# A change to a kernel

A Trainium2 kernel in raw Bass. Each change is traced through the code before it is run; then its result is given, and at the end why.

## The inputs

From the reference program:

~~~python
kernel_name = 'mk_hybrid_d1_jaxref_r8_e53c9d'
_drawn_inputs = setup_inputs
def setup_inputs(seed: int=0):
    np.random.seed(seed)
    _w = jnp.asarray
    def _L0_attn_a_setup():
        import jax, jax.numpy as jnp
        import numpy as np
        EPS = 1e-12
        key = jax.random.key(seed)
        k1, k2 = jax.random.split(key)
        b, n, d = (4, 512, 128)
        x = jax.random.normal(k1, (b, n, d), dtype=jnp.float32)
        W_qkva = jax.random.normal(k2, (3 * d, d), dtype=jnp.float32) * 0.02
        gamma = jnp.ones((d,), dtype=jnp.float32)
        return {'x': x, 'W_qkva': W_qkva, 'gamma': gamma}
    _L0_attn_a_in = _L0_attn_a_setup()
    def _L0_attn_b_setup():
        import jax, jax.numpy as jnp
        import numpy as np
        B, S, D, H = (4, 512, 128, 16)
        HD = D // H
        EPS = 1e-06
        def _feature_map(t):
            return jax.nn.elu(t) + 1.0
        key = jax.random.key(seed)
        ks = jax.random.split(key, 5)
        scale = 0.02
        return {'x': jax.random.normal(ks[0], (B, S, D), dtype=jnp.float32), 'wq': jax.random.normal(ks[1], (D, D), dtype=jnp.float32) * scale, 'wk': jax.random.normal(ks[2], (D, D), dtype=jnp.float32) * scale, 'wv': jax.random.normal(ks[3], (D, D), dtype=jnp.float32) * scale, 'wo': jax.random.normal(ks[4], (D, D), dtype=jnp.float32) * scale}
    _L0_attn_b_in = _L0_attn_b_setup()
    def _L0_ffn_setup():
        import jax, jax.numpy as jnp
        import numpy as np
        D_MODEL, HIDDEN, N_EXPERTS, TOP_K = (128, 256, 8, 2)
        RMS_EPS = 1e-06
        key = jax.random.key(seed)
        ks = jax.random.split(key, 6)
        B, S = (4, 256)
        return {'x': jax.random.normal(ks[0], (B, S, D_MODEL), jnp.float32), 'norm_weight': jnp.ones((D_MODEL,), jnp.float32), 'gate_w': jax.random.normal(ks[1], (N_EXPERTS, D_MODEL), jnp.float32) * 0.02, 'w1': jax.random.normal(ks[2], (N_EXPERTS, HIDDEN, D_MODEL), jnp.float32) * 0.02, 'b1': jnp.zeros((N_EXPERTS, HIDDEN), jnp.float32), 'w2': jax.random.normal(ks[3], (N_EXPERTS, D_MODEL, HIDDEN), jnp.float32) * 0.02, 'b2': jnp.zeros((N_EXPERTS, D_MODEL), jnp.float32)}
    _L0_ffn_in = _L0_ffn_setup()
    _d = {'L0_attn_a_x': _L0_attn_a_in['x'], 'L0_attn_a_W_qkva': _L0_attn_a_in['W_qkva'], 'L0_attn_a_gamma': _L0_attn_a_in['gamma'], 'L0_attn_b_wq': _L0_attn_b_in['wq'], 'L0_attn_b_wk': _L0_attn_b_in['wk'], 'L0_attn_b_wv': _L0_attn_b_in['wv'], 'L0_attn_b_wo': _L0_attn_b_in['wo'], 'L0_ffn_norm_weight': _L0_ffn_in['norm_weight'], 'L0_ffn_gate_w': _L0_ffn_in['gate_w'], 'L0_ffn_w1': _L0_ffn_in['w1'], 'L0_ffn_b1': _L0_ffn_in['b1'], 'L0_ffn_w2': _L0_ffn_in['w2'], 'L0_ffn_b2': _L0_ffn_in['b2']}
    _x0 = _d['L0_attn_a_x']
    _d['L0_attn_a_x'] = jax.random.normal(jax.random.fold_in(jax.random.key(seed), 1), (32, 256, 128), dtype=_x0.dtype)
    del _x0
    return _d
def setup_inputs(seed=0):
    import zlib
    import numpy as np
    out = dict(_drawn_inputs(seed))
    spreads = {'L0_attn_a_gamma': (1.0, 0.6),
     'L0_ffn_norm_weight': (1.0, 0.584),
     'L0_ffn_b1': (0.0, 0.765),
     'L0_ffn_b2': (0.0, 0.1)}
    factors = {'L0_attn_b_wq': 8.0, 'L0_attn_b_wk': 8.0, 'L0_attn_b_wv': 8.0, 'L0_attn_b_wo': 8.0}
    for name, (base, spread) in spreads.items():
        noise = np.random.default_rng([zlib.crc32(name.encode()), seed]).standard_normal(out[name].shape)
        drawn = base * np.exp(spread * noise) if base else spread * noise
        out[name] = jnp.asarray(drawn.astype(out[name].dtype))
    for name, factor in factors.items():
        out[name] = (out[name] * factor).astype(out[name].dtype)
    return out
~~~

## The kernel

This version passes the check below. Parts that the changes do not touch are left out, as marked.

~~~python
from contextlib import ExitStack
import concourse.bass as bass
from concourse import mybir
F32 = mybir.dt.float32
BF16 = mybir.dt.bfloat16
I32 = mybir.dt.int32
U32 = mybir.dt.uint32
ALU = mybir.AluOpType
ACT = mybir.ActivationFunctionType
X = mybir.AxisListType.X
P = 128
HEADS, HD = 16, 8
LN_EPS = 1e-5
# ... lines 14 to 31 stand in the diff
    if not isinstance(value, int) or value > 0:
        eng.wait_ge(sem, value)
def build_hybrid(nc, x_in, w_qkva, gamma, b_wq, b_wk, b_wv, b_wo, norm_w, gate_w, w1, b1, w2, b2, x_out, stages=4):
    B, S, D = x_in.shape
    E, HID, _ = w1.shape
# ... lines 37 to 42 stand in the diff
    E_UNROLL = 8
    AHEAD = 6
    E_STEPS = -(-((2 * HT * P + E * (SLOTS - 1)) // SLOTS) // E_UNROLL) * E_UNROLL
    ROWS = E_STEPS * SLOTS
    SUB = SLOTS // P
    W1C = HID + HC
    SCALE = float(D) ** 0.5
    assert D == P and S == 2 * P and HEADS * HD == D and SLOTS == 2 * P
    x_tiles = x_in.rearrange("b (t p) d -> p (b t) d", p=P)
    out_tiles = x_out.rearrange("b (t p) d -> p (b t) d", p=P)
    tok_rows = [nc.dram_tensor(f"tok_rows{h}", [ROWS, D], F32).ap() for h in range(HALVES)]
    exp_rows = [nc.dram_tensor(f"exp_rows{h}", [ROWS, D], F32).ap() for h in range(HALVES)]
    with ExitStack() as ctx:
        def sb(name, shape, dt=F32):
            return ctx.enter_context(nc.sbuf_tensor(name, shape, dt))
        def sem(name):
            return ctx.enter_context(nc.semaphore(name))
        ps = ctx.enter_context(nc.psum_tensor("ps", [P, 8, 512], F32))
        x = sb("x", [P, TILES, D])
        ident = sb("ident", [P, P])
        before = sb("before", [P, P], BF16)
# ... lines 64 to 80 left out
        nw = sb("nw", [P, 1])
# ... lines 82 to 91 stand in the diff
        yq = sb("yq", [P, 2, QUAD * P])
        t_rows = sb("t_rows", [P, HALVES, HT, D])
        got = sb("got", [P, 2, HT, D])
        logits = sb("logits", [P, HT, E])
        r_a = sb("r_a", [P, HT, E])
# ... lines 97 to 99 left out
        picked = sb("picked", [P, HT, E], BF16)
        tile_tot = sb("tile_tot", [P, E, HT])
        tile_inc = sb("tile_inc", [P, E, HT])
# ... lines 103 to 106 left out
        prob = sb("prob", [P, 2, HALVES, HT])
# ... lines 108 to 111 left out
        slot = sb("slot", [P, 2, HALVES, HT], U32)
# ... lines 113 to 117 left out
        w1s = sb("w1s", [P, 2, W1C])
# ... lines 119 to 125 stand in the diff
        zc = sb("zc", [P, S])
# ... lines 127 to 134 left out
        kx = ts[:, :, :, :].rearrange("p (b g) s d -> p b g (s d)", b=2)
# ... lines 136 to 141 stand in the diff
        wT_done = sem("wT_done")
# ... lines 143 to 150 stand in the diff
            sem(f"g_{n}") for n in ("t", "tT_psum", "tT", "mm", "logits", "res"))
        r_diff, r_exp, r_picked, r_rank, r_slots = (sem(f"r_{n}") for n in ("diff", "exp", "picked", "rank", "slots"))
# ... lines 153 to 159 stand in the diff
            sem(f"e_{n}") for n in ("tT_psum", "tT", "w1", "h_psum", "h", "o_psum", "o"))
        (b_norm, b_xnT_psum, b_xnT_ok, b_qkv, b_expd, b_feat, b_qz, b_den, b_rec, b_recx, b_kt_psum, b_kt, b_st_psum,
         b_st, b_rT, b_q, b_qx, b_v, b_sc, b_masked, b_o_psum, b_o, b_y, b_added) = (sem(f"b_{n}") for n in (
             "norm", "xnT_psum", "xnT_ok", "qkv", "expd", "feat", "qz", "den", "rec", "recx", "kt_psum", "kt", "st_psum",
# ... lines 164 to 169 stand in the diff
            per = 16 // E_UNROLL
# ... lines 171 to 174 left out
        def scores_of(h):
            return t_rows[:, h, :, :].rearrange("p (t g k) d -> p t g k d", t=2, g=4)
        def tile_of(buf, i):
            return buf[:, bass.ds(i, 1), :].rearrange("p a d -> p (a d)")
# ... lines 179 to 182 left out
        def _(sp):
# ... lines 184 to 191 left out
            def experts(call, h):
# ... lines 193 to 200 left out
                def store(m, k):
                    sp.wait_ge(e_o, n0 + m + 1)
                    sp.dma_start(exp_rows[h][bass.ds(m * SLOTS, SLOTS), :].rearrange("(p s) d -> p s d", s=SUB),
                                 o_sb[:, k, :, :]).then_inc(e_stored[k], 16)
                def step(m, k):
                    if not isinstance(m, int) or m + AHEAD < E_STEPS:
                        load(m + AHEAD, (k + AHEAD) % E_UNROLL)
                    store(m, k)
# ... lines 209 to 211 left out
            if stages >= 2:
                for rnd in range(stages // 2):
# ... lines 214 to 224 stand in the diff
            def link(ins):
                links[0] += 1
                ins.then_inc(pchain, 1)
                pool.wait_ge(pchain, links[0])
            nc.gpsimd.memset(got[:, 0, 0:16, :], 0.0).then_inc(zero_tile, 1)
# ... lines 230 to 261 left out
            nc.gpsimd.tensor_tensor(head_pick[:, :], head_pick[:, :], hs4[:, 3, :], ALU.add).then_inc(consts, 1)
# ... lines 263 to 268 left out
            def scatter(call, h):
                pool.wait_ge(r_slots, call + 1)
# ... lines 271 to 274 left out
                                                t_rows[:, h, t, :], None).then_inc(scattered[h], 16)
# ... lines 276 to 287 stand in the diff
                for h in range(HALVES):
                    gather(rnd * HALVES + h, h)
        @block.tensor
        def _(pe):
# ... lines 292 to 327 left out
                def step(i, b):
                    if not isinstance(i, int) or i + 1 < A_STEPS:
                        turn(i + 1, 1 - b)
                    project(i, b)
                    if not is_at(i, 0):
                        back(i - 1, 1 - b)
# ... lines 334 to 336 left out
            def gates(call):
# ... lines 338 to 357 left out
                pe.wait_ge(r_picked, call + 1)
                cols = picked[:, :, :].rearrange("p t e -> p (t e)")
                nc.tensor.matmul(ps[:, 6, 0:HT * E], before[:, :], cols, start=True, stop=True)
                nc.tensor.matmul(ps[:, 7, 0:HT * E], ones[:, :], cols, start=True, stop=True).then_inc(r_rank, 1)
            def experts(call, h):
                n0 = call * E_STEPS
                def turn(m, k):
                    pe.wait_ge(e_loaded[k], rounds(call, m, k) + 16)
# ... lines 366 to 386 left out
                def step(m, k):
                    if not isinstance(m, int) or m + 1 < E_STEPS:
                        turn(m + 1, (k + 1) % E_UNROLL)
                    up(m, k % 2)
                    if not is_at(m, 0):
                        down(m - 1, (k + 1) % 2)
# ... lines 393 to 463 left out
                def step(n, b):
                    more = not isinstance(n, int) or n + 1 < B_STEPS
                    score(n, b, 0, 0)
                    score(n, b, 0, 1)
                    if more:
                        turn(n + 1, 1 - b)
                    score(n, b, 0, 2)
                    score(n, b, 0, 3)
                    if more:
                        project(n + 1, 1 - b)
                    if not is_at(n, 0):
                        back(n - 1, 1 - b)
                    for g in range(4):
                        score(n, b, 1, g)
                    weigh(n, b, 0)
                    if more:
                        denominators(n + 1, 1 - b)
                        states(n + 1, 1 - b)
                    weigh(n, b, 1)
# ... lines 483 to 500 left out
        def _(act):
# ... lines 502 to 512 left out
            act.dma_start(b2_all[:, :, :], b2.rearrange("(a e) d -> a e d", a=1).to_broadcast([P, E, D])).then_inc(w_loaded, 16)
            act.wait_ge(w_loaded, 16 * LOADS)
            act.wait_ge(wT_psum, 1)
            for n in range(4):
                for k in range(2):
                    nc.scalar.activation(w1T[:, 2 * n + k, 0:HID], ps[:, n, k * HID:(k + 1) * HID], ACT.Copy,
                                         scale=nw[:, 0:1])
# ... lines 520 to 523 left out
            nc.scalar.activation(wa[:, :, :].rearrange("p c e -> p (c e)"), ps[:, 0, 0:3 * P], ACT.Copy, scale=gam[:, 0:1])
# ... lines 525 to 547 stand in the diff
                run_steps(act, A_STEPS, 2, step)
            def gates(call):
                n0 = call * G_STEPS
                if call < HALVES:
                    act.wait_ge(a_mm, 3 * A_STEPS * (call + 1))
                for i in range(G_STEPS + 1):
                    b = i % 2
                    if i < G_STEPS:
                        act.wait_ge(g_tT_psum, n0 + i + 1)
                        wait(act, g_mm, n0 + i - 1)
                        nc.scalar.copy(xnT[:, b, :], ps[:, b, :]).then_inc(g_tT, 1)
                    if i:
                        j = i - 1
# ... lines 561 to 570 stand in the diff
                n0 = call * E_STEPS
                def feed(m, b):
                    act.wait_ge(e_tT_psum, n0 + m + 1)
                    wait(act, e_h_psum, n0 + m - 1)
                    nc.scalar.copy(tT[:, b, :], ps[:, b, 0:SLOTS]).then_inc(e_tT, 1)
# ... lines 576 to 581 stand in the diff
                        feed(m + 1, 1 - b)
                    act.wait_ge(e_h_psum, n0 + m + 1)
                    wait(act, e_o_psum, n0 + m - 1)
                    for c in range(HC):
# ... lines 586 to 596 stand in the diff
                    nc.scalar.copy(b_xnT[:, :], ps[:, 0, 0:S]).then_inc(b_xnT_ok, 1)
# ... lines 598 to 629 left out
                def step(n, b):
                    more = not isinstance(n, int) or n + 1 < B_STEPS
# ... lines 632 to 637 stand in the diff
                        split(n + 1, 1 - b)
# ... lines 639 to 661 stand in the diff
                        act.wait_ge(r_slots, rnd * HALVES + h + 1)
                        experts(rnd * HALVES + h, h)
        @block.vector
        def _(dve):
            links = [0]
            def link(ins):
# ... lines 668 to 729 stand in the diff
# ... lines 730 to 735 left out
                    nc.vector.tensor_tensor(yq[:, b, :], yq[:, b, :], ps[:, 2 + b, :], ALU.mult).then_inc(a_yq, 1)
                def add(i):
# ... lines 738 to 742 left out
# ... lines 743 to 755 stand in the diff
            def gates(call, h):
# ... lines 757 to 762 stand in the diff
                        last = normalise(tile_of(t_rows[:, h, :, :], i * QUAD + t), h * HT + i * QUAD + t)
                    last.then_inc(g_t, 1)
                route(call, h)
            def route(call, h):
                V = nc.vector
                tiles = [P, HT, E]
# ... lines 769 to 771 left out
                dve.wait_ge(g_logits, (call + 1) * G_STEPS)
                if call == 0:
                    dve.wait_ge(consts, ALL_CONSTS)
                wait(dve, r_rank, call)
                for src, m, pick in ((logits, m1, pick1), (r_b, m2, pick2)):
# ... lines 777 to 781 left out
                    link(V.tensor_tensor(r_a[:, :, :], r_a[:, :, :], descb, ALU.mult))
                    link(V.tensor_reduce(mi[:, :], r_a[:, :, :], X, ALU.max))
                    link(V.tensor_tensor(pick[:, :, :], per_tile(mi[:, :]), descb, ALU.is_equal))
                V.tensor_tensor(picked[:, :, :], pick1[:, :, :], pick2[:, :, :], ALU.add).then_inc(r_picked, 1)
                wait(dve, combined, call - 1)
                V.tensor_tensor(m2[:, :], m2[:, :], m1[:, :], ALU.subtract).then_inc(r_diff, 1)
                dve.wait_ge(r_exp, call + 1)
                link(V.tensor_scalar(m1[:, :], ex[:, :], 1.0, None, ALU.add))
                link(V.reciprocal(prob[:, 0, h, :], m1[:, :]))
                link(V.tensor_tensor(prob[:, 1, h, :], prob[:, 0, h, :], ex[:, :], ALU.mult))
                dve.wait_ge(r_rank, call + 1)
                te = "p (t e) -> p t e"
                link(V.tensor_copy(tile_tot[:, :, :], ps[:, 7, 0:HT * E].rearrange("p (t e) -> p e t", e=E)))
                flat = "p e t -> p (e t)"
                link(V.tensor_tensor_scan(tile_inc[:, :, :].rearrange(flat), not_first[:, :, :].rearrange(flat),
                                          tile_tot[:, :, :].rearrange(flat), 0.0, ALU.mult, ALU.add))
                link(V.tensor_scalar(cnt_i[:, :], tile_inc[:, :, HT - 1], float(SLOTS - 1), None, ALU.add))
# ... lines 799 to 801 left out
                link(V.tensor_tensor(base[:, :], ends[:, :], cnt_f[:, :], ALU.subtract))
                link(V.tensor_tensor(tile_inc[:, :, :], tile_inc[:, :, :], tile_tot[:, :, :], ALU.subtract))
                link(V.tensor_tensor(tile_inc[:, :, :], tile_inc[:, :, :],
                                     base[:, :].rearrange("p (e a) -> p e a", a=1).to_broadcast([P, E, HT]), ALU.add))
                link(V.tensor_tensor(r_a[:, :, :], ps[:, 6, 0:HT * E].rearrange(te, e=E),
                                     tile_inc[:, :, :].rearrange("p e t -> p t e"), ALU.add))
                for k, pick in enumerate((pick1, pick2)):
                    link(V.tensor_tensor(r_b[:, :, :], r_a[:, :, :], pick[:, :, :], ALU.mult))
                    link(V.tensor_reduce(mi[:, :], r_b[:, :, :], X, ALU.add))
                    link(V.tensor_copy(slot[:, k, h, :], mi[:, :]))
# ... lines 812 to 816 left out
                V.tensor_scalar(step_exp[:, h, :], step_e[:, :], float(E - 1), None, ALU.min).then_inc(r_slots, 1)
            def experts(call, h):
                n0 = call * E_STEPS
                def step(m, k):
                    dve.wait_ge(e_o_psum, n0 + m + 1)
                    wait(dve, e_stored[k], rounds(call, m, k))
                    e = dve.value_load(step_exp[0:1, h, bass.ds(m, 1)], min_val=0, max_val=E - 1)
# ... lines 824 to 856 stand in the diff
# ... lines 857 to 866 left out
                    nc.vector.tensor_tensor(qz[:, :], zc[:, :], qk[:, b, 0, :], ALU.mult).then_inc(b_qz, 1)
# ... lines 868 to 873 left out
                def middle(m, b):
# ... lines 875 to 881 left out
                    nc.vector.tensor_tensor(state[:, b, 0:P], ps[:, 2, S + 2 * HEADS:S + 2 * HEADS + P], head_diag[:, :],
                                            ALU.mult).then_inc(b_st, 1)
                    dve.wait_ge(b_rT, n0 + m + 1)
                    nc.vector.tensor_tensor(qk[:, b, 0, :], qk[:, b, 0, :], ps[:, 0, 0:S], ALU.mult).then_inc(b_q, 1)
                def add(n):
                    dve.wait_ge(b_y, n0 + n + 1)
                    xs = x[:, bass.ds(t0 + n * 2, 2), :]
                    nc.vector.tensor_tensor(xs, xs, ps[:, 7, S:2 * S].rearrange("p (t d) -> p t d", d=D), ALU.add
                                            ).then_inc(b_added, 1)
                    dve.wait_ge(b_added, n0 + n + 1)
                    for t in range(2):
                        tile_stats(t0 + n * 2 + t)
                def step(n, b):
# ... lines 895 to 902 stand in the diff
                        features(n + 1, 1 - b)
                    if not is_at(n, 0):
                        add(n - 1)
                    for g in range(4):
# ... lines 907 to 951 stand in the diff
# ... lines 952 to 966 left out
~~~

## The check

Each version is built for the chip and then run in the instruction-level simulator with its race detector on. The run must end, and the outputs must be finite and agree with the reference within bounds. A version can fail by a data race, a semaphore race, a deadlock, NaN or inf, wrong values, a read of memory that it has not written, or a refusal by the build. The simulator fills memory that was never written with NaN and refuses most reads of bytes that still belong to an earlier tile. The race detector takes semaphore waits and drains, with what follows from them, as order. Queue order serves between TensorE's matmuls and transposes, except in the row-tile case below; on another engine it does not order a compute instruction's write after an earlier compute instruction's read, whatever the distance. It also counts as data races, when nothing orders them, two engines on one PSUM bank and 32-partition quadrant, reads included; two matmuls from different row tiles of one tiling mode into one bank and quadrant; and two Pool instructions in which different Q7 cores both read or both write the same 16 partitions, the cores being counted from each operand's start partition. A wait on an engine's compute instruction covers its earlier compute instructions. Most reads of SBUF or PSUM bytes last written under another tensor's name are refused, padding included.

## Change 1, to the kernel above

~~~diff
--- before.py
+++ after.py
@@ -14,18 +14,22 @@
 A_EPS = 1e-12
 RMS_EPS = 1e-6
 B_EPS = 1e-6
+PARTS = 2
 HALVES = 2
 QUAD = 4
 SLOTS = 256
 BIG = 3.0e38
-def run_steps(eng, steps, unroll, body):
-    for m in range(unroll):
-        body(m, m)
-    with eng.Fori(1, steps // unroll - 1) as n:
+def straight(lo, hi, unroll, body):
+    for m in range(lo, hi):
+        body(m, m % unroll)
+def looped(eng, lo, hi, unroll, body):
+    with eng.Fori(lo // unroll, hi // unroll) as n:
         for j in range(unroll):
             body(n * unroll + j, j)
-    for m in range(steps - unroll, steps):
-        body(m, m % unroll)
+def run_steps(eng, steps, unroll, body):
+    straight(0, unroll, unroll, body)
+    looped(eng, unroll, steps - unroll, unroll, body)
+    straight(steps - unroll, steps, unroll, body)
 def is_at(step, n):
     return isinstance(step, int) and step == n
 def wait(eng, sem, value):
@@ -37,6 +41,9 @@
     HC = HID // P
     TILES = B * S // P
     HT = TILES // HALVES
+    PT = HT // PARTS
+    CHUNKS = HT // QUAD
+    PART_CHUNKS = PT // QUAD
     A_STEPS = HT // QUAD
     B_STEPS = HT * P // S
     G_STEPS = HT // QUAD
@@ -82,10 +89,11 @@
         stats = sb("stats", [P, TILES, 6])
         mean = sb("mean", [P, TILES])
         var = sb("var", [P, TILES])
-        rstd = sb("rstd", [P, TILES])
+        n_scale = sb("n_scale", [P, TILES])
+        n_bias = sb("n_bias", [P, TILES])
         res_scale = sb("res_scale", [P, TILES])
         res_bias = sb("res_bias", [P, TILES])
-        sv = sb("sv", [P, 6, HT])
+        sv = sb("sv", [P, 6, 2 * HT])
         xn = sb("xn", [P, 2, QUAD, D])
         xnT = sb("xnT", [P, 2, QUAD * P])
         gate = sb("gate", [P, 2, QUAD * P])
@@ -119,7 +127,7 @@
         hT = sb("hT", [P, 2, HC, SLOTS])
         o_sb = sb("o_sb", [P, E_UNROLL, SUB, D])
         VW = HEADS // 4 * (P + HD)
-        b_xn = sb("b_xn", [P, 2, 2, D])
+        b_xn = xn
         b_xnT = sb("b_xnT", [P, S])
         b_exp = sb("b_exp", [P, 2 * S])
         qk = sb("qk", [P, 2, 2, S])
@@ -136,6 +144,7 @@
         state = gate
         oT = yq
         x_loaded = [sem(f"x_loaded{n}") for n in range(HALVES)]
+        scaled_a, scaled_f, scaled_b = (sem(f"scaled_{n}") for n in "afb")
         w_loaded = sem("w_loaded")
         consts = sem("consts")
         wT_psum = sem("wT_psum")
@@ -143,8 +152,6 @@
         chain = sem("chain")
         pchain = sem("pchain")
         first_bn = sem("first_bn")
-        ve_ready = sem("ve_ready")
-        sqrt_ready = sem("sqrt_ready")
         a_xn, a_xnT_psum, a_xnT, a_mm, a_gate, a_scan, a_yq, a_back, a_added = (
             sem(f"a_{n}") for n in ("xn", "xnT_psum", "xnT", "mm", "gate", "scan", "yq", "back", "added"))
         g_t, g_tT_psum, g_tT, g_mm, g_logits, g_res = (
@@ -153,7 +160,7 @@
         zeroed = [sem(f"zeroed{h}") for h in range(HALVES)]
         zero_tile = sem("zero_tile")
         scattered = [sem(f"scattered{h}") for h in range(HALVES)]
-        gathered = [sem(f"gathered{h}") for h in range(HALVES)]
+        gathered = [[sem(f"gathered{h}_{q}") for q in range(PARTS)] for h in range(HALVES)]
         e_loaded = [sem(f"e_loaded{k}") for k in range(E_UNROLL)]
         e_stored = [sem(f"e_stored{k}") for k in range(E_UNROLL)]
         e_tT_psum, e_tT, e_w1, e_h_psum, e_h, e_o_psum, e_o = (
@@ -164,6 +171,7 @@
              "st", "rT", "q", "qx", "v", "sc", "masked", "o_psum", "o", "y", "added"))
         b_clip, b_keys, b_eps, b_kx = (sem(f"b_{n}") for n in ("clip", "keys", "eps", "kx"))
         vx_zero = sem("vx_zero")
+        first_added = sem("first_added")
         combined = sem("combined")
         stored = sem("stored")
         def rounds(call, m, k):
@@ -214,11 +222,11 @@
                     for h in range(HALVES):
                         experts(rnd * HALVES + h, h)
             for h in range(HALVES):
-                sp.wait_ge(combined, (stages // 2 - 1) * HALVES + h + 1)
-                if stages == 3:
-                    sp.wait_ge(b_added, 2 * B_STEPS)
-                sp.dma_start(out_tiles[:, h * HT:(h + 1) * HT, :], x[:, h * HT:(h + 1) * HT, :]).then_inc(stored, 16)
-            sp.wait_ge(stored, 16 * HALVES)
+                for q in range(PARTS):
+                    sp.wait_ge(combined, (HALVES + h) * CHUNKS + (q + 1) * PART_CHUNKS)
+                    tiles = slice(h * HT + q * PT, h * HT + (q + 1) * PT)
+                    sp.dma_start(out_tiles[:, tiles, :], x[:, tiles, :]).then_inc(stored, 16)
+            sp.wait_ge(stored, 16 * HALVES * PARTS)
         @block.gpsimd
         def _(pool):
             links = [0]
@@ -276,12 +284,13 @@
             def gather(call, h):
                 for k in range(E_UNROLL):
                     pool.wait_ge(e_stored[k], 16 * (E_STEPS // E_UNROLL) * (call + 1))
-                wait(pool, combined, call)
-                for t in range(HT):
-                    for k in range(2):
-                        pool.indirect_dma_start(got[:, k, t, :], None, exp_rows[h],
-                                                bass.IndirectOffsetOnAxis(ap=slot[:, k, h, t:t + 1], axis=0)
-                                                ).then_inc(gathered[h], 16)
+                for q in range(PARTS):
+                    wait(pool, combined, (call - 1) * CHUNKS + (q + 1) * PART_CHUNKS)
+                    for t in range(q * PT, (q + 1) * PT):
+                        for k in range(2):
+                            pool.indirect_dma_start(got[:, k, t, :], None, exp_rows[h],
+                                                    bass.IndirectOffsetOnAxis(ap=slot[:, k, h, t:t + 1], axis=0)
+                                                    ).then_inc(gathered[h][q], 16)
             for rnd in range(stages // 2):
                 for h in range(HALVES):
                     scatter(rnd * HALVES + h, h)
@@ -525,23 +534,31 @@
             nc.scalar.activation(gT[:, :], ps[:, 0, 3 * P:3 * P + E], ACT.Copy, scale=nw[:, 0:1])
             nc.scalar.copy(w1T[:, :, HID:W1C], ps[:, 0, 3 * P + E:3 * P + E + E * HC].rearrange("p (e c) -> p e c", c=HC)
                            ).then_inc(wT_done, 1)
-            sqrts = [0]
-            def root(src, dst):
-                sqrts[0] += 1
-                act.wait_ge(ve_ready, sqrts[0])
-                nc.scalar.activation(dst, src, ACT.Sqrt).then_inc(sqrt_ready, 1)
+            def normalise(dst, t):
+                return nc.scalar.activation(dst, tile_of(x, t), ACT.Identity, bias=n_bias[:, bass.ds(t, 1)],
+                                            scale=n_scale[:, bass.ds(t, 1)])
             def layer_a(h):
                 n0 = h * A_STEPS
                 def copy_xnT(i, b):
                     act.wait_ge(a_xnT_psum, n0 + i + 1)
                     wait(act, a_mm, 3 * (n0 + i - 1))
                     nc.scalar.copy(xnT[:, b, :], ps[:, 0, :]).then_inc(a_xnT, 1)
+                def norm(i, b):
+                    wait(act, a_xnT_psum, n0 + i - 1)
+                    for t in range(QUAD):
+                        last = normalise(xn[:, b, t, :], h * HT + i * QUAD + t)
+                    last.then_inc(a_xn, 1)
                 def step(i, b):
                     if not isinstance(i, int) or i + 1 < A_STEPS:
                         copy_xnT(i + 1, 1 - b)
                     act.wait_ge(a_mm, (n0 + i) * 3 + 1)
                     wait(act, a_scan, n0 + i - 1)
                     nc.scalar.activation(gate[:, b, :], ps[:, 6 + b, :], ACT.Sigmoid).then_inc(a_gate, 1)
+                    if not isinstance(i, int) or i + 2 < A_STEPS:
+                        norm(i + 2, b)
+                act.wait_ge(scaled_a, h + 1)
+                norm(0, 0)
+                norm(1, 1)
                 if h and stages >= 2:
                     act.wait_ge(g_mm, h * G_STEPS)
                 copy_xnT(0, 0)
@@ -561,10 +578,6 @@
                         act.wait_ge(g_mm, n0 + j + 1)
                         nc.scalar.copy(logits[:, j * QUAD:(j + 1) * QUAD, :].rearrange("p t e -> p (t e)"),
                                        ps[:, 2 + j % 2, 0:QUAD * E]).then_inc(g_logits, 1)
-                        for t in range(call % HALVES * HT + j * QUAD, call % HALVES * HT + (j + 1) * QUAD):
-                            last = nc.scalar.activation(x[:, t, :], x[:, t, :], ACT.Identity, bias=res_bias[:, t:t + 1],
-                                                        scale=res_scale[:, t:t + 1])
-                        last.then_inc(g_res, 1)
                 act.wait_ge(r_diff, call + 1)
                 nc.scalar.activation(ex[:, :], m2[:, :], ACT.Exp).then_inc(r_exp, 1)
             def experts(call, h):
@@ -576,6 +589,10 @@
                     e = act.value_load(step_exp[0:1, h, bass.ds(m, 1)], min_val=0, max_val=E - 1)
                     wait(act, e_h, n0 + m - 1)
                     nc.scalar.copy(w1s[:, b, :], tile_of(w1T, e)).then_inc(e_w1, 1)
+                def residual(m):
+                    t = h * HT + m
+                    nc.scalar.activation(tile_of(x, t), tile_of(x, t), ACT.Identity, bias=res_bias[:, bass.ds(t, 1)],
+                                         scale=res_scale[:, bass.ds(t, 1)]).then_inc(g_res, 1)
                 def step(m, k):
                     b = k % 2
                     if not isinstance(m, int) or m + 1 < E_STEPS:
@@ -586,11 +603,20 @@
                         last = nc.scalar.activation(hT[:, b, c, :], ps[:, 2 + b, c * SLOTS:(c + 1) * SLOTS], ACT.Gelu,
                                                     bias=w1s[:, b, HID + c:HID + c + 1])
                     last.then_inc(e_h, 1)
+                def step_and_residual(m, k):
+                    step(m, k)
+                    residual(m)
                 feed(0, 0)
-                run_steps(act, E_STEPS, E_UNROLL, step)
+                straight(0, E_UNROLL, E_UNROLL, step_and_residual)
+                looped(act, E_UNROLL, HT, E_UNROLL, step_and_residual)
+                straight(HT, E_STEPS, E_UNROLL, step)
             def layer_b(h):
-                scores = scores_of(h)
                 n0 = h * B_STEPS
+                def norm(m, b):
+                    wait(act, b_xnT_psum, n0 + m - 1)
+                    for t in range(2):
+                        last = normalise(b_xn[:, b, t, :], h * HT + 2 * m + t)
+                    last.then_inc(b_norm, 1)
                 def front(m, b):
                     act.wait_ge(b_xnT_psum, n0 + m + 1)
                     wait(act, b_qkv, n0 + m)
@@ -632,6 +658,8 @@
                     if more:
                         front(n + 1, 1 - b)
                     out(n, b, 0)
+                    if not isinstance(n, int) or n + 2 < B_STEPS:
+                        norm(n + 2, b)
                     if more:
                         middle(n + 1, 1 - b)
                         split_keys(n + 1, 1 - b)
@@ -639,23 +667,27 @@
                     out(n, b, 1)
                 if h == 0:
                     act.wait_ge(vx_zero, 1)
+                act.wait_ge(scaled_b, 1 if h == 0 else 3)
+                norm(0, 0)
+                norm(1, 1)
                 front(0, 0)
                 middle(0, 0)
                 split_keys(0, 0)
                 split(0, 0)
-                run_steps(act, B_STEPS, 2, step)
+                early = PT // 2 - 2
+                straight(0, 2, 2, step)
+                looped(act, 2, early, 2, step)
+                if h == 0:
+                    act.wait_ge(scaled_b, 2)
+                looped(act, early, B_STEPS - 2, 2, step)
+                straight(B_STEPS - 2, B_STEPS, 2, step)
             for rnd in range(2):
                 for h in range(HALVES):
                     if rnd == 0:
-                        root(sv[:, 0, :], sv[:, 1, :])
-                        root(sv[:, 0, :], sv[:, 3, :])
                         layer_a(h)
                     elif stages >= 3:
-                        root(sv[:, 0, :], sv[:, 1, :])
                         layer_b(h)
                     if rnd * 2 + 2 <= stages:
-                        root(sv[:, 0, :], sv[:, 1, :])
-                        root(sv[:, 0, :], sv[:, 3, :])
                         gates(rnd * HALVES + h)
                 for h in range(HALVES):
                     if rnd * 2 + 2 <= stages:
@@ -668,62 +700,63 @@
                 links[0] += 1
                 ins.then_inc(chain, 1)
                 dve.wait_ge(chain, links[0])
-            sqrts = [0]
-            def inv_root(dst, scratch, n):
-                v, r = sv[:, 0, :], sv[:, n, :]
-                sqrts[0] += 1
-                dve.wait_ge(sqrt_ready, sqrts[0])
-                link(nc.vector.reciprocal(r, r))
-                link(nc.vector.tensor_tensor(sv[:, 4, :], r, r, ALU.mult))
-                link(nc.vector.tensor_tensor(sv[:, 4, :], sv[:, 4, :], v, ALU.mult))
-                link(nc.vector.tensor_scalar(sv[:, 4, :], sv[:, 4, :], -0.5, 1.5, ALU.mult, ALU.add))
-                link(nc.vector.tensor_tensor(dst, r, sv[:, 4, :], ALU.mult))
-            def moments(h):
-                sl = slice(h * HT, (h + 1) * HT)
+            def inv_roots(cols):
+                v, r, w = (sv[:, k, 0:cols] for k in (0, 1, 2))
+                link(nc.vector.tensor_scalar(r.bitcast(I32), v.bitcast(I32), -0.5, float(0x5f3759df), ALU.mult, ALU.add))
+                for _ in range(3):
+                    link(nc.vector.tensor_tensor(w, r, r, ALU.mult))
+                    link(nc.vector.scalar_tensor_tensor(out=w, in0=w, scalar=-0.5, in1=v, op0=ALU.mult, op1=ALU.mult))
+                    link(nc.vector.scalar_tensor_tensor(out=r, in0=w, scalar=1.5, in1=r, op0=ALU.add, op1=ALU.mult))
+            def moments(t0, n):
+                sl = slice(t0, t0 + n)
                 me, qe, mo, qo = (stats[:, sl, k] for k in (1, 2, 4, 5))
-                link(nc.vector.tensor_tensor(sv[:, 0, :], me, mo, ALU.subtract))
-                link(nc.vector.tensor_tensor(sv[:, 0, :], sv[:, 0, :], sv[:, 0, :], ALU.mult))
-                link(nc.vector.tensor_scalar(sv[:, 0, :], sv[:, 0, :], 0.25, None, ALU.mult))
-                link(nc.vector.tensor_tensor(sv[:, 1, :], qe, qo, ALU.add))
-                link(nc.vector.scalar_tensor_tensor(out=var[:, sl], in0=sv[:, 1, :], scalar=1.0 / D, in1=sv[:, 0, :],
-                                                    op0=ALU.mult, op1=ALU.add))
-                link(nc.vector.tensor_tensor(sv[:, 1, :], me, mo, ALU.add))
-                link(nc.vector.tensor_scalar(mean[:, sl], sv[:, 1, :], 0.5, None, ALU.mult))
-                nc.vector.tensor_scalar(sv[:, 0, :], var[:, sl], LN_EPS, None, ALU.add).then_inc(ve_ready, 1)
-                inv_root(rstd[:, sl], sv, 1)
-            def scale_a(h):
-                sl = slice(h * HT, (h + 1) * HT)
-                link(nc.vector.tensor_tensor(sv[:, 0, :], rstd[:, sl], rstd[:, sl], ALU.mult))
-                link(nc.vector.tensor_tensor(sv[:, 0, :], sv[:, 0, :], var[:, sl], ALU.mult))
-                link(nc.vector.tensor_scalar(sv[:, 0, :], sv[:, 0, :], float(D), A_EPS * A_EPS, ALU.mult, ALU.max))
-                nc.vector.tensor_copy(sv[:, 2, :], sv[:, 0, :]).then_inc(ve_ready, 1)
-                inv_root(sv[:, 2, :], sv, 3)
-                link(nc.vector.tensor_scalar(sv[:, 2, :], sv[:, 2, :], SCALE, None, ALU.mult))
-                link(nc.vector.tensor_tensor(rstd[:, sl], rstd[:, sl], sv[:, 2, :], ALU.mult))
-            def scale_f(h):
-                sl = slice(h * HT, (h + 1) * HT)
-                nc.vector.tensor_scalar(res_scale[:, sl], rstd[:, sl], 1.0, None, ALU.add)
-                nc.vector.scalar_tensor_tensor(out=res_bias[:, sl], in0=mean[:, sl], scalar=-1.0, in1=rstd[:, sl],
-                                               op0=ALU.mult, op1=ALU.mult)
-                link(nc.vector.tensor_tensor(sv[:, 0, :], rstd[:, sl], rstd[:, sl], ALU.mult))
-                link(nc.vector.tensor_tensor(sv[:, 0, :], sv[:, 0, :], var[:, sl], ALU.mult))
-                link(nc.vector.tensor_scalar(sv[:, 0, :], sv[:, 0, :], RMS_EPS, None, ALU.add))
-                nc.vector.tensor_copy(sv[:, 2, :], sv[:, 0, :]).then_inc(ve_ready, 1)
-                inv_root(sv[:, 2, :], sv, 3)
-                link(nc.vector.tensor_tensor(rstd[:, sl], rstd[:, sl], sv[:, 2, :], ALU.mult))
+                d, q, m = (sv[:, k, 0:n] for k in (0, 1, 2))
+                nc.vector.tensor_tensor(d, me, mo, ALU.subtract)
+                nc.vector.tensor_tensor(q, qe, qo, ALU.add)
+                link(nc.vector.tensor_tensor(m, me, mo, ALU.add))
+                nc.vector.tensor_scalar(mean[:, sl], m, 0.5, None, ALU.mult)
+                link(nc.vector.scalar_tensor_tensor(out=d, in0=d, scalar=0.25, in1=d, op0=ALU.mult, op1=ALU.mult))
+                link(nc.vector.scalar_tensor_tensor(out=var[:, sl], in0=q, scalar=1.0 / D, in1=d, op0=ALU.mult,
+                                                    op1=ALU.add))
+            def set_bias(t0, n, dst, scale):
+                return nc.vector.scalar_tensor_tensor(out=dst[:, t0:t0 + n], in0=mean[:, t0:t0 + n], scalar=-1.0,
+                                                      in1=scale, op0=ALU.mult, op1=ALU.mult)
+            def scale_a(t0, n, nth):
+                sl = slice(t0, t0 + n)
+                moments(t0, n)
+                link(nc.vector.tensor_scalar(sv[:, 0, 0:n], var[:, sl], LN_EPS, A_EPS * A_EPS / D, ALU.add, ALU.mult))
+                link(nc.vector.tensor_tensor(sv[:, 0, 0:n], sv[:, 0, 0:n], var[:, sl], ALU.max))
+                inv_roots(n)
+                nc.vector.tensor_copy(n_scale[:, sl], sv[:, 1, 0:n])
+                set_bias(t0, n, n_bias, sv[:, 1, 0:n]).then_inc(scaled_a, 1)
+                dve.wait_ge(scaled_a, nth)
+            def scale_b(t0, n, nth):
+                sl = slice(t0, t0 + n)
+                moments(t0, n)
+                link(nc.vector.tensor_scalar(sv[:, 0, 0:n], var[:, sl], LN_EPS, None, ALU.add))
+                inv_roots(n)
+                nc.vector.tensor_copy(n_scale[:, sl], sv[:, 1, 0:n])
+                set_bias(t0, n, n_bias, sv[:, 1, 0:n]).then_inc(scaled_b, 1)
+                dve.wait_ge(scaled_b, nth)
+            def scale_f(t0, n, nth):
+                sl = slice(t0, t0 + n)
+                moments(t0, n)
+                link(nc.vector.tensor_scalar(sv[:, 0, 0:n], var[:, sl], LN_EPS, None, ALU.add))
+                link(nc.vector.scalar_tensor_tensor(out=sv[:, 0, n:2 * n], in0=sv[:, 0, 0:n], scalar=RMS_EPS,
+                                                    in1=var[:, sl], op0=ALU.mult, op1=ALU.add))
+                inv_roots(2 * n)
+                nc.vector.tensor_scalar(res_scale[:, sl], sv[:, 1, 0:n], 1.0, None, ALU.add)
+                set_bias(t0, n, res_bias, sv[:, 1, 0:n])
+                nc.vector.tensor_copy(n_scale[:, sl], sv[:, 1, n:2 * n]).then_inc(scaled_f, 1)
+                dve.wait_ge(scaled_f, nth)
             def normalise(dst, t):
-                return nc.vector.tensor_scalar(dst, tile_of(x, t), mean[:, bass.ds(t, 1)], rstd[:, bass.ds(t, 1)],
+                return nc.vector.tensor_scalar(dst, tile_of(x, t), mean[:, bass.ds(t, 1)], n_scale[:, bass.ds(t, 1)],
                                                ALU.subtract, ALU.mult)
             def tile_stats(t):
                 return nc.vector.bn_stats(tile_of(stats, t), tile_of(x, t))
             def layer_a(h):
                 n0 = h * A_STEPS
                 t0 = h * HT
-                def norm(i, b):
-                    wait(dve, a_xnT_psum, n0 + i - 1)
-                    for t in range(QUAD):
-                        last = normalise(xn[:, b, t, :], t0 + i * QUAD + t)
-                    last.then_inc(a_xn, 1)
                 def scan(i, b):
                     dve.wait_ge(a_gate, n0 + i + 1)
                     dve.wait_ge(a_mm, (n0 + i) * 3 + 3)
@@ -743,13 +776,14 @@
                     for t in range(QUAD):
                         tile_stats(t0 + i * QUAD + t)
                 def step(i, b):
-                    if not isinstance(i, int) or i + 2 < A_STEPS:
-                        norm(i + 2, b)
                     scan(i, b)
+                    if h == 0:
+                        for t in range(QUAD):
+                            tile_stats(HT + i * QUAD + t)
                     if not is_at(i, 0):
                         add(i - 1)
-                norm(0, 0)
-                norm(1, 1)
+                if h == 0:
+                    dve.wait_ge(x_loaded[1], 16)
                 run_steps(dve, A_STEPS, 2, step)
                 add(A_STEPS - 1)
                 link(nc.vector.tensor_copy(sv[:, 4, 0:1], sv[:, 5, 0:1]))
@@ -757,6 +791,7 @@
                 n0 = call * G_STEPS
                 if call == 0:
                     dve.wait_ge(wT_psum, 2)
+                dve.wait_ge(scaled_f, call + 1)
                 wait(dve, scattered[h], 16 * 2 * HT * (call // HALVES))
                 with dve.Fori(0, G_STEPS) as i:
                     for t in range(QUAD):
@@ -824,33 +859,47 @@
                     nc.vector.tensor_tensor(o_sb[:, k, :, :], ps[:, 4 + k % 2, 0:SLOTS].rearrange("p (s d) -> p s d", d=D),
                                             b2_all[:, bass.ds(e, 1), :].to_broadcast([P, SUB, D]), ALU.add
                                             ).then_inc(e_o, 1)
-                run_steps(dve, E_STEPS, E_UNROLL, step)
-            def combine(call, h):
-                dve.wait_ge(gathered[h], 16 * 2 * HT * (call // HALVES + 1))
-                dve.wait_ge(g_res, (call + 1) * G_STEPS)
-                for k in range(2):
-                    with dve.Fori(0, HT // 4) as i:
-                        for j in range(4):
-                            t = i * 4 + j
-                            xt = tile_of(x, h * HT + t)
-                            last = nc.vector.scalar_tensor_tensor(out=xt, in0=tile_of(got[:, k, :, :], t),
-                                                                  scalar=prob[:, k, h, bass.ds(t, 1)], in1=xt,
-                                                                  op0=ALU.mult, op1=ALU.add)
-                    link(nc.vector.tensor_copy(sv[:, 4, 0:1], sv[:, 5, 0:1]))
-                with dve.Fori(0, HT // 4) as i:
-                    for j in range(4):
-                        tile_stats(h * HT + i * 4 + j)
-                nc.vector.tensor_copy(sv[:, 4, 0:1], sv[:, 5, 0:1]).then_inc(combined, 1)
-                dve.wait_ge(combined, call + 1)
+                if h == 0:
+                    run_steps(dve, E_STEPS, E_UNROLL, step)
+                else:
+                    def step_and_combine(m, k):
+                        step(m, k)
+                        if k % 2:
+                            combine(call - 1, (m - first) // 2)
+                    first = E_STEPS - 2 * E_UNROLL
+                    straight(0, E_UNROLL, E_UNROLL, step)
+                    looped(dve, E_UNROLL, first, E_UNROLL, step)
+                    straight(first, first + E_UNROLL, E_UNROLL, step_and_combine)
+                    if call < HALVES:
+                        link(nc.vector.tensor_copy(sv[:, 4, 0:1], sv[:, 5, 0:1]))
+                        scale_b(0, PT, 1)
+                    straight(first + E_UNROLL, E_STEPS, E_UNROLL, step)
+            def wait_gathered(call, q):
+                dve.wait_ge(gathered[call % HALVES][q], 16 * 2 * PT * (call // HALVES + 1))
+            def combine(call, c):
+                h = call % HALVES
+                n = call * CHUNKS + c
+                if is_at(c, 0):
+                    wait_gathered(call, 0)
+                    dve.wait_ge(g_res, (call + 1) * HT)
+                if is_at(c, PART_CHUNKS):
+                    wait_gathered(call, 1)
+                for k, done in enumerate((first_added, combined)):
+                    for j in range(QUAD):
+                        t = c * QUAD + j
+                        xt = tile_of(x, h * HT + t)
+                        last = nc.vector.scalar_tensor_tensor(out=xt, in0=tile_of(got[:, k, :, :], t),
+                                                              scalar=prob[:, k, h, bass.ds(t, 1)], in1=xt,
+                                                              op0=ALU.mult, op1=ALU.add)
+                    last.then_inc(done, 1)
+                    dve.wait_ge(done, n + 1)
+                if call < HALVES:
+                    for j in range(QUAD):
+                        tile_stats(h * HT + c * QUAD + j)
             def layer_b(h):
                 scores = scores_of(h)
                 n0 = h * B_STEPS
                 t0 = h * HT
-                def norm(m, b):
-                    wait(dve, b_xnT_psum, n0 + m - 1)
-                    for t in range(2):
-                        last = normalise(b_xn[:, b, t, :], t0 + 2 * m + t)
-                    last.then_inc(b_norm, 1)
                 def features(m, b):
                     dve.wait_ge(b_expd, n0 + m + 1)
                     wait(dve, b_o_psum, 2 * (n0 + m) - 2)
@@ -895,8 +944,6 @@
                     more = not isinstance(n, int) or n + 1 < B_STEPS
                     mask(n, b, 0, 0)
                     mask(n, b, 0, 1)
-                    if not isinstance(n, int) or n + 2 < B_STEPS:
-                        norm(n + 2, b)
                     mask(n, b, 0, 2)
                     mask(n, b, 0, 3)
                     if more:
@@ -907,45 +954,53 @@
                         mask(n, b, 1, g)
                     if more:
                         middle(n + 1, 1 - b)
-                norm(0, 0)
-                norm(1, 1)
                 features(0, 0)
                 middle(0, 0)
-                run_steps(dve, B_STEPS, 2, step)
+                if h == 0:
+                    def step_and_second_part(n, b):
+                        step(n, b)
+                        combine(0, n + PART_CHUNKS)
+                    def step_and_second_half(n, b):
+                        step(n, b)
+                        combine(1, n - (B_STEPS - CHUNKS))
+                    straight(0, PART_CHUNKS, 2, step_and_second_part)
+                    link(nc.vector.tensor_copy(sv[:, 4, 0:1], sv[:, 5, 0:1]))
+                    scale_b(PT, PT, 2)
+                    looped(dve, PART_CHUNKS, B_STEPS - CHUNKS, 2, step)
+                    wait_gathered(1, 0)
+                    wait_gathered(1, 1)
+                    dve.wait_ge(g_res, 2 * HT)
+                    looped(dve, B_STEPS - CHUNKS, B_STEPS - 2, 2, step_and_second_half)
+                    straight(B_STEPS - 2, B_STEPS, 2, step_and_second_half)
+                else:
+                    run_steps(dve, B_STEPS, 2, step)
                 add(B_STEPS - 1)
                 link(nc.vector.tensor_copy(sv[:, 4, 0:1], sv[:, 5, 0:1]))
             dve.wait_ge(consts, ALL_CONSTS)
             nc.vector.memset(vx[:, :, :, :], 0.0).then_inc(vx_zero, 1)
-            for h in range(HALVES):
-                dve.wait_ge(x_loaded[h], 16)
-                with dve.Fori(0, HT // 4) as i:
-                    for j in range(4):
-                        tile_stats(h * HT + i * 4 + j)
-                link(nc.vector.tensor_copy(sv[:, 4, 0:1], sv[:, 5, 0:1]))
+            dve.wait_ge(x_loaded[0], 16)
+            with dve.Fori(0, CHUNKS) as i:
+                for j in range(QUAD):
+                    tile_stats(i * QUAD + j)
+            link(nc.vector.tensor_copy(sv[:, 4, 0:1], sv[:, 5, 0:1]))
+            scale_a(0, HT, 1)
             for rnd in range(2):
                 for h in range(HALVES):
                     if rnd == 0:
-                        moments(h)
-                        scale_a(h)
                         layer_a(h)
-                    elif stages >= 3:
-                        combine(h, h)
-                        moments(h)
+                        if h == 0:
+                            scale_a(HT, HT, 2)
+                    else:
                         layer_b(h)
-                    if rnd * 2 + 2 <= stages:
-                        moments(h)
-                        scale_f(h)
-                        gates(rnd * HALVES + h, h)
+                        if h == 0:
+                            scale_b(HT, HT, 3)
+                    scale_f(h * HT, HT, rnd * HALVES + h + 1)
+                    gates(rnd * HALVES + h, h)
                 for h in range(HALVES):
-                    if rnd * 2 + 2 <= stages:
-                        experts(rnd * HALVES + h, h)
-                if rnd * 2 + 2 <= stages < rnd * 2 + 3:
-                    for h in range(HALVES):
-                        combine(rnd * HALVES + h, h)
-            if stages == 1:
-                link(nc.vector.tensor_copy(sv[:, 4, 0:1], sv[:, 5, 0:1]))
-                nc.vector.tensor_copy(sv[:, 4, 0:1], sv[:, 5, 0:1]).then_inc(combined, 1)
-                dve.wait_ge(combined, call + 1)
+                    experts(rnd * HALVES + h, h)
+            for call, c0 in ((HALVES, PART_CHUNKS), (HALVES + 1, 0)):
+                for c in range(c0, CHUNKS):
+                    combine(call, c)
 _INS = ['L0_attn_a_x', 'L0_attn_a_W_qkva', 'L0_attn_a_gamma', 'L0_attn_b_wq', 'L0_attn_b_wk', 'L0_attn_b_wv',
         'L0_attn_b_wo', 'L0_ffn_norm_weight', 'L0_ffn_gate_w', 'L0_ffn_w1', 'L0_ffn_b1', 'L0_ffn_w2', 'L0_ffn_b2']
 STAGES = 4
~~~

### Trace

1. Hunks in order.
   - Helpers `straight`/`looped`. With TILES=64: HT=32, PT=16, CHUNKS=8, PART_CHUNKS=4, A_STEPS=8, B_STEPS=16, E_STEPS=40.
   - Buffers: `rstd` becomes `n_scale`/`n_bias`, `sv` widens to 64 columns, `b_xn = xn`.
   - Semaphores: `scaled_a/f/b` and `first_added` are new, `gathered` is split per part, `ve_ready`/`sqrt_ready` go.
   - SP and Pool count `combined` in chunks.
   - ACT: `root` goes. Both layers' `norm` move to it, and the residual moves from gates to experts.
   - DVE: bit-trick inverse root, half-1 statistics inside `layer_a(0)`, `combine` by chunk inside experts and `layer_b(0)`.
   - No tensor-engine line changes.

2. Is there space? `sv` adds 768 bytes and the bias array 256, while the separate `b_xn` (2048 bytes) goes. The footprint shrinks.

3. Is the inverse root sound? The seed is `-0.5*int(v) + 0x5f3759df`. The Trainium skill says VectorE computes integers in fp32, exact only below 2^24, so the seed loses some low mantissa bits. Three Newton trips `r=(1.5-0.5vr²)r` absorb that. The layer A input `max(var, (var+eps)*A_EPS²/D)` equals the old product of two roots times SCALE. For the FFN, the inverse root of `var+RMS_EPS*(var+eps)` is likewise algebraically the old pair. `res_scale` and `res_bias` keep their formulas.

4. Are DVE's unlinked instructions ordered? In `moments`, d and q precede the linked m. The mean write is covered by the next link, which is on d. In `scale_f` three trailing writes precede `wait_ge(scaled_f, nth)`. Rows 0, 1, 2 are reused only after a link or one of the `scaled_a`, `scaled_f`, `scaled_b` waits. These close.

5. Do the chunk counts close?
   - `experts(1)`: first=24. Steps 25, 27, 29, 31 run `combine(0, 0..3)`, reaching `combined`=4. `gathered[0][0]` needs 16*2*16=512.
   - Pool's `gather(1)` part 0 waits for 4, and part 1 waits for 8.
   - `layer_b(0)`: steps 0 to 3 run chunks 4 to 7, reaching 8. Then `gathered[1][*]` can fill, and steps 8 to 15 run `combine(1, 0..7)`, reaching 16.
   - Round 1: chunks 0..3 of call 2 reach 20, the final loop reaches 32. SP waits for 20, 24, 28, 32.
   - `g_res` rises 32 per call (steps 0..31) and is waited at 32, 64, 96, 128.
   No cycle appears.

6. Does ACT read scales before they exist? In `layer_b(0)`, early=6: steps 0..5 issue norm up to 7, so tiles up to 15, under `scaled_b`≥1. Step 6 issues norm(8), tile 16, after `scaled_b`≥2. DVE raises 2 after its step 3, which needs nothing from ACT's step 6. Half 1 waits for 3. These close.

7. Can the residual collide with `x` readers? ACT enters experts after `r_slots`, which DVE raises after `gates` has read `x`. DVE's combine waits on `g_res`. Layer norm reads on ACT precede the DVE adds through `a_xn`/`b_norm` and the tensor engine. `xn` reuse across halves waits `n0+i-1`=7 then 8 (layer A), 15 then 16 (layer B). These close.

8. The moved `norm` also removes an order. Before, DVE raised `a_xn`, so the tensor engine's half 1 could not begin until DVE had finished `route(0)`. Does anything replace that? The DVE sequence is `layer_a(0)`, `scale_a(HT, HT, 2)`, `scale_f`, `gates(0)`. So `scaled_a` reaches 2 before `route(0)` starts.
   - ACT's `gates(0)` ends with `act.wait_ge(r_diff, call + 1)` and the Exp raising `r_exp`. ACT then enters `layer_a(1)`: `scaled_a`≥2 is already met, so `norm(0, 0)` and `norm(1, 1)` run and `a_xn` becomes 9 and 10.
   - DVE meanwhile waits `r_exp`, does the probabilities, waits `r_rank`, reads `ps[:, 7, 0:HT * E]`, runs the scan and the base arithmetic, and only then reads `ps[:, 6, 0:HT * E]`.

9. What does the tensor engine write then? Its `gates(0)` ends in the two rank matmuls into banks 6 and 7. `layer_a(1)` follows: turn(0) fills bank 0, which ACT copies after `g_mm`≥8, already met. Project then feeds `ps[:, 6 + b, :]`, which ACT's Sigmoid reads: step 0, b=0 gives bank 6; step 1 gives bank 7. Reuse waits of the layer's own kind (`a_scan`, `a_yq`) were met in half 0. The waits printed on ACT (`scaled_a`, `g_mm`, `a_xnT_psum`) depend on nothing DVE does after `r_diff`. So no printed line puts DVE's bank 6 read ahead of the matmul into bank 6. The Trainium skill says a TensorE write and a VectorE read of one bank and quadrant collide whatever the columns, and the rank values could be overwritten too.

10. Could an unseen line close it? The tensor engine's `turn` and `project` for layer A are left out, so a wait on `r_slots` there cannot be excluded. The three lines after its `step` are about what a first turn, the loop and a last back need. The old dependency made such a wait unnecessary, and the diff adds none.

11. Similar gaps: `layer_b(1)` may start under `scaled_b`=3 while `route(2)` reads banks 6 and 7, and `layer_b(0)` may start under `scaled_b`=1 while DVE still reads banks 4 and 5 of expert steps 38 and 39. The Q/K/V banks of layer B are not printed, so these stay open.

12. Weighing: arithmetic, chunk counts, SBUF reuse and deadlock close. The bank 6 and 7 overlap between `route(0)` on DVE and `layer_a(1)`'s projection is unordered on the printed lines and would be met first, in round 0. The forecast is a data race on PSUM, with the reservation that a left-out tensor-engine wait would turn this into a pass.

Verdict before the run: it fails with a data race (chance of passing: 36 in 100).

### Result

The version failed with a data race.

~~~text
PsumBankConflict: PSUM bank conflict (core 0): DVE READ(ps) and the earlier PE WRITE(ps) both use PSUM bank 6, partitions 0-31, and nothing orders them: the earlier instruction is PE instruction #200 and engine DVE is only synchronized with PE instructions through #191.
Prior Instruction I-2893 :  PE Matmult wait:S[a_yq]>=7 out=[dt.float32@ps_set+3072:[[4096, 128], [1, 512]]] in=[dt.float32@xnT_set:[[1024, 128], [1, 512]], dt.float32@wa_set+256:[[384, 128], [1, 128]]] start_tensor_calc=True stop_tensor_calc=True tile_size=(128, 128) tile_position=(0, 0)  update:S[a_mm]++1
Current Instruction I-13837 : DVE TensorTensor wait:S[chain]>=70 out=[dt.float32@r_a_set:[[256, 128], [1, 256]]] in=[dt.float32@ps_set+3072:[[4096, 128], [1, 256]], dt.float32@tile_inc_set:[[256, 128], [1, 32], [32, 8]]] op=AluOpType.add  update:S[chain]++1
~~~

## Trying a fix

Steps 8 and 9 found it: PE #200 is `layer_a(1)`'s projection into bank 6, unordered with `route(0)`'s DVE read at `chain` 70; DVE knows PE only through #191. ACT's first `norm` needs `r_slots`. `layer_b` gets the same gate, plus `e_o` for step 11's expert banks.

~~~diff
--- before.py
+++ after.py
@@ -558,4 +558,5 @@
                         norm(i + 2, b)
                 act.wait_ge(scaled_a, h + 1)
+                wait(act, r_slots, h)
                 norm(0, 0)
                 norm(1, 1)
@@ -669,4 +670,6 @@
                     act.wait_ge(vx_zero, 1)
                 act.wait_ge(scaled_b, 1 if h == 0 else 3)
+                act.wait_ge(r_slots, HALVES + h)
+                act.wait_ge(e_o, HALVES * E_STEPS)
                 norm(0, 0)
                 norm(1, 1)
~~~

`r_slots` rises after both PSUM reads of `route`, and `a_xn` or `b_norm` carries that to the tensor engine. `e_o` at 80 covers the expert reads of round 0. DVE needs only `r_exp` and expert work that ACT has already issued, so no cycle appears. The remaining risk is an order inside the left-out layer B lines or the shared `xn`, hidden until now by the first fault. Chance of passing: 75 in 100.

The patched version passed the check.

The run confirms that `r_slots` orders `route(0)` before `layer_a(1)`; the patched version was not run on a chip. The patch cures the race with more order than needed: `norm(0, 0)` and `norm(1, 1)` no longer overlap the tail of `route(0)`. No run tested the `layer_b` waits alone, so they are unproven. "DVE needs only `r_exp` and expert work" is false: it also waits on `r_rank`, `gathered` and `e_stored`. The path through `a_xn` or `b_norm` to PE guesses at left-out lines.

## Why change 1 failed

The deciding rule is the checker's, and the Trainium skill's PSUM page states it too: a TensorE write and a VectorE read of one bank and quadrant need an order. Before the change, DVE's own place in `route(0)` supplied it, ahead of its `norm(0, 0)`. By that page a chip raises `PSUM_COLLISION` and may read wrong data when they overlap; a matmul that lands first overwrites the ranks. No chip was run.

The trace in hindsight. Steps 8 and 9 decided it, and both hold: step 8 found the order that the moved `norm` removes, and step 9 followed it to the bank 6 write.

In step 3 it is the inverse root of the layer A input, not the input itself, that equals the old product of two roots times `SCALE`; the race does not turn on this.

Steps 9, 10 and 11 rested on left-out tensor-engine lines. The message settles the doubt of step 10: the matmul's own wait is on `a_yq`, at a half 0 value, and nothing orders the matmul against DVE's read in `route(0)`.

Of step 11, the patched version puts a wait ahead of both places, `r_slots` for banks 6 and 7 at `route(2)` and `e_o` for banks 4 and 5 of the expert steps. The first run stopped before either place, so it leaves open whether they were races without the waits.

To carry over. When a producer step moves from one engine to another, list what the old engine finished before raising that semaphore, and check that each access among it is still ordered before any later work that conflicts with it. In PSUM, accesses by two engines conflict when they share a bank and quadrant, reads included.
